# A change to a kernel

A Trainium2 kernel in raw Bass. Each change is traced through the code before it is run; then its result is given, and at the end why.

## The inputs

From the reference program:

~~~python
kernel_name = 'mk_dlrm_tower_d1_rec_r8_f150d3'
~~~

The reference program's inputs, by name, type and shape:

~~~text
dense_ctx: float32 [512, 16]
ids: int32 [512, 39]
tbl_0: float32 [12500, 16]
tbl_1: float32 [125000, 16]
tbl_2: float32 [1250, 16]
tbl_3: float32 [1000, 16]
tbl_4: float32 [1250, 16]
tbl_5: float32 [1000, 16]
tbl_6: float32 [12500, 16]
tbl_7: float32 [1250, 16]
tbl_8: float32 [1250, 16]
tbl_9: float32 [125000, 16]
tbl_10: float32 [1250, 16]
tbl_11: float32 [1000, 16]
tbl_12: float32 [125000, 16]
tbl_13: float32 [12500, 16]
tbl_14: float32 [125000, 16]
tbl_15: float32 [1250, 16]
tbl_16: float32 [125000, 16]
tbl_17: float32 [125000, 16]
tbl_18: float32 [1000, 16]
tbl_19: float32 [1000, 16]
tbl_20: float32 [125000, 16]
tbl_21: float32 [1000, 16]
tbl_22: float32 [1250, 16]
tbl_23: float32 [1250, 16]
tbl_24: float32 [125000, 16]
tbl_25: float32 [125000, 16]
tbl_26: float32 [1250, 16]
tbl_27: float32 [125000, 16]
tbl_28: float32 [1250, 16]
tbl_29: float32 [125000, 16]
tbl_30: float32 [1250, 16]
tbl_31: float32 [12500, 16]
tbl_32: float32 [12500, 16]
tbl_33: float32 [1250, 16]
tbl_34: float32 [1000, 16]
tbl_35: float32 [125000, 16]
tbl_36: float32 [1250, 16]
tbl_37: float32 [1250, 16]
tbl_38: float32 [12500, 16]
W_top1: float32 [272, 512]
b_top1: float32 [512]
W_top2: float32 [512, 256]
b_top2: float32 [256]
W_top3: float32 [256, 1]
L0_rec_W0: float32 [1521, 128]
L0_rec_W1: float32 [2496, 128]
L0_rec_W2: float32 [2496, 128]
L0_rec_b0: float32 [128]
L0_rec_b1: float32 [128]
L0_rec_b2: float32 [128]
~~~

## The kernel

This version passes the check below.

~~~python
from contextlib import ExitStack
import numpy as np
import concourse.bass as bass
from concourse import mybir
F32 = mybir.dt.float32
F32R = mybir.dt.float32r
I32 = mybir.dt.int32
ALU = mybir.AluOpType
ACT = mybir.ActivationFunctionType
AX = mybir.AxisListType
B, F, D = 512, 39, 16
S = 128
G = S // 2
CB = 32
N = CB * D
CH = B // CB
FG = 128 // CB
NG = -(-F // FG)
LAST = (F - (NG - 1) * FG) * CB
WRAP_G = 5
XROWS = F + WRAP_G * FG
R = F // 2 + 1
P0 = 3 * F
T0 = -(-R // 3)
K0_LAST = (R - 3 * (T0 - 1)) * F
T1 = -(-F // 2)
K1_LAST = (F - 2 * (T1 - 1)) * G
TH = T1 // 2
H1, H2 = 512, 256
ZD = 2 * S
DC = 16
TILES = [T0, T1, T1]
KLAST = [K0_LAST, K1_LAST, K1_LAST]
PLAN = [
    [("S", 0, 3), ("N", 3, 4)],
    [("S", 0, 3), ("N", 3, 4), ("S", 7, 3), ("N", 10, 4), ("S", 14, 3), ("N", 17, 3)],
    [("N", 19, 1), ("N", 17, 2), ("S", 10, 3), ("N", 13, 4), ("S", 0, 3), ("N", 3, 4), ("N", 7, 3)],
]
PE_ORDER = [[1, 0], [1, 0, 3, 2, 5, 4], [0, 1, 3, 2, 5, 6, 4]]
HALF_DONE = [None, 3, 4]
NMAX, SMAX = 4, 3
RING = {"N": 3, "S": 3}
PER_LAYER = {k: [sum(g[0] == k for g in p) for p in PLAN] for k in "NS"}
PER_CHUNK = {k: sum(v) for k, v in PER_LAYER.items()}
S_TILES = SMAX * PER_CHUNK["S"]
assert all(PER_CHUNK[k] % RING[k] == 0 for k in "NS") and CH % 2 == 0
assert all(sorted(t for _, a, n in p for t in range(a, a + n)) == list(range(TILES[l])) for l, p in enumerate(PLAN))
W_LOADS = sum(1 + (t + n == T1 and n > 1) for p in PLAN[1:] for _, t, n in p)
def first_group(kind, layer, c):
    n0, n1, n2 = PER_LAYER[kind]
    each = PER_CHUNK[kind]
    if layer == 1:
        return c * each + n0
    if layer == 2:
        return CH * each - n2 if isinstance(c, int) and c == CH - 1 else c * each + 2 * n0 + n1
    return 0 if isinstance(c, int) and c == 0 else c * each - n2
def group_number(layer, c, i):
    kind = PLAN[layer][i][0]
    at = sum(g[0] == kind for g in PLAN[layer][:i])
    number = first_group(kind, layer, c) + at
    slot = (number if isinstance(number, int) else first_group(kind, layer, 2) + at) % RING[kind]
    return number, slot
def s_weight(layer, i):
    return SMAX * (sum(PER_LAYER["S"][:layer]) + sum(g[0] == "S" for g in PLAN[layer][:i]))
def n_weight(layer, i):
    return sum(g[2] for g in PLAN[layer][:i] if g[0] == "N")
def run_steps(eng, step):
    step(0, 0, 0)
    step(1, 0, 0)
    step(0, 1, 1)
    with eng.Fori(0, CH - 2, 2) as c0:
        for u in range(2):
            step(2, c0 + u, u)
            step(1, c0 + (u + 1), (u + 1) % 2)
            step(0, c0 + (u + 2), u)
    step(2, CH - 2, 0)
    step(1, CH - 1, 1)
    step(2, CH - 1, 1)
def is_chunk(c, k):
    return isinstance(c, int) and c == k
def build(nc, tables, ids, offs, dense, w0a, w0b, w1, w2, wt1, wt2, cols, out):
    with ExitStack() as ctx:
        def sb(name, shape, dt=F32):
            return ctx.enter_context(nc.sbuf_tensor(name, shape, dt))
        def psum(name, shape):
            return ctx.enter_context(nc.psum_tensor(name, shape, F32))
        def sem(name):
            return ctx.enter_context(nc.semaphore(name))
        xt = nc.dram_tensor("xt_scratch", (CH, XROWS, N), F32, kind="Internal").ap()
        ids_sb = sb("ids_sb", [128, CH * NG], I32)
        offs_sb = sb("offs_sb", [128, NG], I32)
        idx_sb = sb("idx_sb", [128, 2, NG], I32)
        gath = sb("gath", [128, 2, NG, D])
        wn_sb = [sb(f"wn{l}", [128, sum(g[2] for g in PLAN[l] if g[0] == "N"), S]) for l in range(3)]
        wh_sb = sb("wh_sb", [128, S_TILES, S], F32R)
        wl_sb = sb("wl_sb", [128, S_TILES, S], F32R)
        cols_sb = sb("cols_sb", [128, 3 + H1 // 128 + 2 * (H2 // 128)])
        bias = cols_sb[:, 0:3]
        bt1_sb = cols_sb[:, 3:3 + H1 // 128]
        bt2_sb = cols_sb[:, 3 + H1 // 128:3 + (H1 + H2) // 128]
        wt3_sb = cols_sb[:, 3 + (H1 + H2) // 128:3 + (H1 + 2 * H2) // 128]
        base = sb("base", [128, N])
        rot = sb("rot", [128, T0, N])
        xlo = sb("xlo", [128, 2, TH, N])
        xhi = sb("xhi", [128, T1 - TH, N])
        zn = sb("zn", [128, RING["N"], NMAX, N])
        zs = sb("zs", [128, RING["S"], SMAX, N])
        zh = sb("zh", [128, RING["S"], SMAX, N], F32R)
        zl = sb("zl", [128, RING["S"], SMAX, N], F32R)
        direct = sb("direct", [128, 3, N])
        zt = sb("zt", [128, 4, B])
        y_sb = sb("y_sb", [1, B])
        w0a_sb = zn[:, 0, :, :].rearrange("p a (b s) -> p (a b) s", s=S)
        w0b_sb = zn[:, 1, :, :].rearrange("p a (b s) -> p (a b) s", s=S)
        wst = zs[:, 0:2, :, :].rearrange("p r a (b s) -> p (r a b) s", s=S)
        m1 = zn[:, 0, 0:H1 // 128, :]
        m2 = zn[:, 1, 0:H2 // 128, :]
        wt1_sb = rot[:, 0:4, :]
        wt2_sb = rot[:, 4:6, :].rearrange("p a (b n) -> p (a b) n", n=H2)
        acc = [psum(f"acc{i}", [128, N]) for i in range(3)]
        h_ps = [psum(f"h{i}", [128, N]) for i in range(2)]
        base_ps = psum("base_ps", [128, N])
        pm = [psum(f"pm{i}", [128, B]) for i in range(2)] + h_ps
        s_ids = sem("s_ids")
        s_idx = sem("s_idx")
        s_w0 = sem("s_w0")
        s_w0zero = sem("s_w0zero")
        s_fold = sem("s_fold")
        s_w = sem("s_w")
        s_wh = sem("s_wh")
        s_wl = sem("s_wl")
        s_cols = sem("s_cols")
        s_wt = sem("s_wt")
        s_gathered = [sem(f"s_gathered{i}") for i in range(2)]
        s_stored = [sem(f"s_stored{i}") for i in range(2)]
        s_rot = sem("s_rot")
        s_base = sem("s_base")
        s_xlo = [sem(f"s_xlo{i}") for i in range(2)]
        s_xhi = sem("s_xhi")
        s_ready = {"N": sem("s_nready"), "S": sem("s_sready")}
        s_used = {"N": sem("s_nused"), "S": sem("s_sused")}
        s_hi = sem("s_hi")
        s_lo = sem("s_lo")
        s_hready = [None, sem("s_hready1"), sem("s_hready2")]
        s_evac = [sem(f"s_evac{i}") for i in range(3)]
        s_summed = [sem(f"s_summed{i}") for i in range(3)]
        s_m1 = sem("s_m1")
        s_m1r = sem("s_m1r")
        s_m2 = sem("s_m2")
        s_m2r = sem("s_m2r")
        s_y = sem("s_y")
        s_yc = sem("s_yc")
        s_out = sem("s_out")
        def done(eng, layer, c, groups):
            kind = PLAN[layer][groups - 1][0]
            k = sum(g[0] == kind for g in PLAN[layer][:groups])
            eng.wait_ge(s_ready[kind], first_group(kind, layer, c) + k)
        block = ctx.enter_context(nc.Block())
        @block.gpsimd
        def _(pool):
            nc.gpsimd.memset(w0b_sb[0:64, 0, :], 0.0).then_inc(s_w0zero, 1)
            pool.wait_ge(s_ids, 32)
            def index(c, slot):
                nc.gpsimd.tensor_tensor(idx_sb[:, slot, :], ids_sb[:, bass.ds(c * NG, NG)], offs_sb[:, :],
                                        ALU.add).then_inc(s_idx, 1)
            def gather(slot, js):
                for j in js:
                    p = 128 if j < NG - 1 else LAST
                    nc.gpsimd.indirect_dma_start(
                        gath[0:p, slot, j, :], None, tables,
                        bass.IndirectOffsetOnAxis(ap=idx_sb[0:p, slot, j:j + 1], axis=0),
                    ).then_inc(s_gathered[slot], 16)
            def indexed(c):
                pool.wait_ge(s_idx, c + 1)
                pool.nop(nofuse=True)
            def low(layer, c, i):
                number, slot = group_number(layer, c, i)
                tiles = PLAN[layer][i][2]
                p = P0 if layer == 0 else 128
                pool.wait_ge(s_hi, number + 1)
                nc.gpsimd.tensor_tensor(zl[0:p, slot, 0:tiles, :], zs[0:p, slot, 0:tiles, :],
                                        zh[0:p, slot, 0:tiles, :].bitcast(F32), ALU.subtract).then_inc(s_lo, 1)
            def lows(layer, c):
                for i, g in enumerate(PLAN[layer]):
                    if g[0] == "S":
                        low(layer, c, i)
            def body(c, slot, stored):
                work = [(l, d, i) for l, d in ((2, 0), (1, 1), (0, 2)) for i, g in enumerate(PLAN[l]) if g[0] == "S"]
                per = -(-NG // (len(work) - 1))
                for k, (l, d, i) in enumerate(work):
                    low(l, c + d, i)
                    if stored is not None:
                        if k == 0:
                            pool.wait_ge(s_stored[slot], stored)
                            index(c + 3, slot)
                            indexed(c + 3)
                        gather(slot, range(k * per, min(NG, k * per + per)))
            for c in range(2):
                index(c, c)
                indexed(c)
                gather(c, range(NG))
            pool.wait_ge(s_stored[0], 48)
            index(2, 0)
            indexed(2)
            gather(0, range(NG))
            lows(0, 0)
            lows(1, 0)
            lows(0, 1)
            with pool.Fori(0, (CH - 4) // 2) as i:
                for u in range(2):
                    body(i * 2 + u, 1 - u, i * 48 + 48 * (u + 1))
            body(CH - 4, 1, 48 * ((CH - 4) // 2 + 1))
            body(CH - 3, 0, None)
            lows(2, CH - 2)
            lows(1, CH - 1)
            lows(2, CH - 1)
        @block.sync
        def _(sp):
            sp.dma_start(ids_sb[:, :], ids).then_inc(s_ids, 16)
            sp.dma_start(offs_sb[:, :], offs).then_inc(s_ids, 16)
            def store(c, slot, n):
                sp.wait_ge(s_gathered[slot], n * (16 * NG))
                g = gath[:, slot, :, :]
                m = (NG - 1) * FG
                sp.dma_start(xt[c, 0:m, :].rearrange("(j q) (b d) -> (q b) j d", q=FG, d=D),
                             g[:, 0:NG - 1, :]).then_inc(s_stored[slot], 16)
                sp.dma_start(xt[c, m:F, :].rearrange("q (b d) -> (q b) d", d=D),
                             g[0:LAST, NG - 1, :]).then_inc(s_stored[slot], 16)
                sp.dma_start(xt[c, F:XROWS, :].rearrange("(j q) (b d) -> (q b) j d", q=FG, d=D),
                             g[:, 0:WRAP_G, :]).then_inc(s_stored[slot], 16)
            def fields(c, first, dims):
                return bass.AP(tensor=xt.tensor, offset=c * (XROWS * N) + first * N,
                               ap=[[n * N, count] for n, count in dims] + [[1, N]])
            def load_rot(c):
                for j in range(3):
                    nt = (R - j + 2) // 3
                    sp.dma_start(base[j * F:(j + 1) * F, :], fields(c, 0, [[1, F]])).then_inc(s_rot, 16)
                    sp.dma_start(rot[j * F:(j + 1) * F, 0:nt, :],
                                 fields(c, j, [[1, F], [3, nt]])).then_inc(s_rot, 16)
            def load_x(c, dst, t0, t1, s):
                for half in range(2):
                    tn = t1 if half == 0 or t1 < T1 else F // 2
                    sp.dma_start(dst[half * G:(half + 1) * G, 0:tn - t0, :],
                                 fields(c, 2 * t0 + half, [[0, G], [2, tn - t0]])).then_inc(s, 16)
            def load_lo(c, slot):
                load_x(c, xlo[:, slot, :, :], 0, TH, s_xlo[slot])
            def load_hi(c):
                load_x(c, xhi[:, :, :], TH, T1, s_xhi)
            store(0, 0, 1)
            sp.wait_ge(s_stored[0], 48)
            load_rot(0)
            load_lo(0, 0)
            load_hi(0)
            store(1, 1, 1)
            sp.wait_ge(s_stored[1], 48)
            done(sp, 0, 0, len(PLAN[0]))
            load_rot(1)
            load_lo(1, 1)
            with sp.Fori(1, CH // 2) as i:
                for u in range(2):
                    c = i * 2 + u
                    store(c, u, i + 1)
                    sp.wait_ge(s_stored[u], i * 48 + 48)
                    done(sp, 0, c - 1, len(PLAN[0]))
                    load_rot(c)
                    done(sp, 2, c - 2, HALF_DONE[2])
                    load_hi(c - 1)
                    done(sp, 2, c - 2, len(PLAN[2]))
                    load_lo(c, u)
            done(sp, 2, CH - 2, HALF_DONE[2])
            load_hi(CH - 1)
            done(sp, 0, CH - 1, len(PLAN[0]))
            sp.dma_start(wt1_sb[G:128, 0, :], wt1[0:G, :]).then_inc(s_wt, 16)
            sp.dma_start(wt1_sb[G:128, 1, :], wt1[G:2 * G, :]).then_inc(s_wt, 16)
            sp.dma_start(wt1_sb[:, 2, :], wt1[2 * G:ZD, :]).then_inc(s_wt, 16)
            sp.dma_start(wt1_sb[0:DC, 3, :], wt1[ZD:ZD + DC, :]).then_inc(s_wt, 16)
            sp.dma_start(zt[0:DC, 3, :], dense).then_inc(s_wt, 16)
            sp.dma_start(wt2_sb, wt2.rearrange("(k p) n -> p k n", p=128)).then_inc(s_wt, 16)
            sp.wait_ge(s_yc, 1)
            sp.dma_start(out.rearrange("b o -> o b"), y_sb[:, :]).then_inc(s_out, 16)
            sp.wait_ge(s_out, 16)
        @block.vector
        def _(dve):
            dve.wait_ge(s_w0zero, 1)
            dve.wait_ge(s_w0, 80)
            for i, (kind, t0, n) in enumerate(PLAN[0]):
                dst, at = (wn_sb[0], n_weight(0, i)) if kind == "N" else (wst, s_weight(0, i))
                whole = n - (t0 + n == T0)
                nc.vector.tensor_tensor(dst[0:P0, at:at + whole, :], w0a_sb[0:P0, t0:t0 + whole, :],
                                        w0b_sb[0:P0, t0:t0 + whole, :], ALU.add).then_inc(s_fold, 1)
                if t0 + n == T0:
                    nc.vector.tensor_tensor(dst[0:K0_LAST, at + whole, :], w0a_sb[0:K0_LAST, T0 - 1, :],
                                            w0b_sb[0:K0_LAST, T0 - 1, :], ALU.add).then_inc(s_fold, 1)
            for l in range(3):
                a, b = SMAX * sum(PER_LAYER["S"][:l]), SMAX * sum(PER_LAYER["S"][:l + 1])
                p = P0 if l == 0 else 128
                dve.wait_ge(s_wh, l + 1)
                nc.vector.tensor_tensor(wl_sb[0:p, a:b, :], wst[0:p, a:b, :], wh_sb[0:p, a:b, :].bitcast(F32),
                                        ALU.subtract).then_inc(s_wl, 1)
            dve.wait_ge(s_wl, 3)
            def sum_over_d(layer, c, n):
                p0 = 0 if layer == 2 else G
                dve.wait_ge(s_evac[layer], n)
                nc.vector.tensor_reduce(
                    zt[p0:128, layer, bass.ds(c * CB, CB)],
                    direct[p0:128, layer, :].rearrange("p (b d) -> p b d", d=D),
                    AX.X, ALU.add).then_inc(s_summed[layer], 1)
            def x_tiles(layer, par, p, t, n):
                if layer == 0:
                    return rot[0:p, t:t + n, :]
                return xlo[0:p, par, t:t + n, :] if t < TH else xhi[0:p, t - TH:t - TH + n, :]
            def step(layer, c, par):
                for i, (kind, t0, n) in enumerate(PLAN[layer]):
                    number, slot = group_number(layer, c, i)
                    if not isinstance(number, int) or number >= RING[kind]:
                        dve.wait_ge(s_used["N"] if kind == "N" else s_lo, number - (RING[kind] - 1))
                    if i == 0 and layer == 0:
                        dve.wait_ge(s_rot, c * 96 + 96)
                        dve.wait_ge(s_base, c + 1)
                    if i == 0 and layer > 0:
                        dve.wait_ge(s_hready[layer], c + 1)
                    if i == 0 and layer == 1:
                        dve.wait_ge(s_xlo[par], (c - par) * 16 + 32)
                    if i == HALF_DONE[1] and layer == 1:
                        dve.wait_ge(s_xhi, c * 32 + 32)
                    other = base_ps if layer == 0 else h_ps[layer - 1]
                    p = P0 if layer == 0 else 128
                    z = zn if kind == "N" else zs
                    ragged = t0 + n == TILES[layer]
                    if n > ragged:
                        m = n - ragged
                        ins = nc.vector.tensor_tensor(z[0:p, slot, 0:m, :], x_tiles(layer, par, p, t0, m),
                                                      other[0:p, :].unsqueeze(1).broadcast_to([p, m, N]), ALU.mult)
                    if ragged:
                        k = KLAST[layer]
                        ins = nc.vector.tensor_tensor(z[0:k, slot, n - 1, :], x_tiles(layer, par, k, t0 + n - 1, 1)[:, 0, :],
                                                      other[0:k, :], ALU.mult)
                    ins.then_inc(s_ready[kind], 1)
                    if layer == 2 and i == 2:
                        sum_over_d(1, c, c + 1)
                    if layer == 1 and i == 2:
                        sum_over_d(0, c, c + 1)
                if layer == 0 and not isinstance(c, int):
                    sum_over_d(2, c - 2, c - 1)
                if layer == 2 and is_chunk(c, CH - 1):
                    sum_over_d(2, c - 1, c)
            run_steps(dve, step)
            sum_over_d(2, CH - 1, CH)
            dve.wait_ge(s_y, 1)
            nc.vector.tensor_copy(y_sb[:, :], acc[2][0:1, :]).then_inc(s_yc, 1)
        @block.tensor
        def _(pe):
            pe.wait_ge(s_fold, 1 + len(PLAN[0]))
            pe.wait_ge(s_wl, 3)
            def step(layer, c, par):
                if is_chunk(c, 0) and layer == 1:
                    pe.wait_ge(s_w, W_LOADS * 16)
                if layer < 2 and not is_chunk(c, 0):
                    pe.wait_ge(s_evac[layer], c)
                if layer == 0 and not isinstance(c, int):
                    pe.wait_ge(s_evac[2], c - 1)
                if layer == 2 and is_chunk(c, CH - 1):
                    pe.wait_ge(s_evac[2], c)
                out_ps = acc[layer][:, :]
                for o, i in enumerate(PE_ORDER[layer]):
                    kind, t0, n = PLAN[layer][i]
                    number, slot = group_number(layer, c, i)
                    pe.wait_ge(s_ready["N"] if kind == "N" else s_lo, number + 1)
                    for k in range(n):
                        t = t0 + k
                        p = (P0 if layer == 0 else 128) if t < TILES[layer] - 1 else KLAST[layer]
                        first, last = o == 0 and k == 0, o == len(PLAN[layer]) - 1 and k == n - 1
                        if kind == "N":
                            mm = nc.tensor.matmul(out_ps, wn_sb[layer][0:p, n_weight(layer, i) + k, :],
                                                  zn[0:p, slot, k, :], start=first, stop=last)
                        else:
                            a = s_weight(layer, i) + k
                            nc.tensor.matmul(out_ps, wl_sb[0:p, a, :], zh[0:p, slot, k, :], start=first, stop=False)
                            nc.tensor.matmul(out_ps, wh_sb[0:p, a, :], zl[0:p, slot, k, :], start=False, stop=False)
                            mm = nc.tensor.matmul(out_ps, wh_sb[0:p, a, :], zh[0:p, slot, k, :], start=False, stop=last)
                    mm.then_inc(s_used[kind], 1)
            run_steps(pe, step)
            pe.wait_ge(s_wt, 16 * 6)
            pe.wait_ge(s_cols, 16)
            pe.wait_ge(s_summed[0], CH)
            pe.wait_ge(s_summed[1], CH)
            for m in range(H1 // 128):
                ms = slice(m * 128, (m + 1) * 128)
                nc.tensor.matmul(pm[m][:, :], wt1_sb[0:DC, 3, ms], zt[0:DC, 3, :], start=True, stop=False)
                for k in range(2):
                    nc.tensor.matmul(pm[m][:, :], wt1_sb[G:128, k, ms], zt[G:128, k, :], start=False, stop=False)
            pe.wait_ge(s_summed[2], CH)
            for m in range(H1 // 128):
                nc.tensor.matmul(pm[m][:, :], wt1_sb[:, 2, m * 128:(m + 1) * 128], zt[:, 2, :],
                                 start=False, stop=True).then_inc(s_m1, 1)
            for k in range(H1 // 128):
                pe.wait_ge(s_m1r, k + 1)
                for m in range(H2 // 128):
                    mm = nc.tensor.matmul(acc[m][:, :], wt2_sb[:, k, m * 128:(m + 1) * 128], m1[:, k, :],
                                          start=(k == 0), stop=(k == H1 // 128 - 1))
                    if k == H1 // 128 - 1:
                        mm.then_inc(s_m2, 1)
            pe.wait_ge(s_evac[2], CH)
            for k in range(H2 // 128):
                pe.wait_ge(s_m2r, k + 1)
                mm = nc.tensor.matmul(acc[2][0:1, :], wt3_sb[:, k:k + 1], m2[:, k, :],
                                      start=(k == 0), stop=(k == H2 // 128 - 1))
            mm.then_inc(s_y, 1)
        @block.scalar
        def _(act):
            act.dma_start(w0a_sb[0:P0, 0:T0 - 1, :], w0a[0:P0 * (T0 - 1), :].rearrange("(t p) s -> p t s", p=P0)
                          ).then_inc(s_w0, 16)
            act.dma_start(w0a_sb[0:K0_LAST, T0 - 1, :], w0a[P0 * (T0 - 1):, :]).then_inc(s_w0, 16)
            act.wait_ge(s_w0zero, 1)
            act.dma_start(w0b_sb[F:P0, 0, :], w0b[0:2 * F, :]).then_inc(s_w0, 16)
            act.dma_start(w0b_sb[0:P0, 1:T0 - 1, :],
                          w0b[2 * F:2 * F + P0 * (T0 - 2), :].rearrange("(t p) s -> p t s", p=P0)
                          ).then_inc(s_w0, 16)
            act.dma_start(w0b_sb[0:K0_LAST, T0 - 1, :], w0b[2 * F + P0 * (T0 - 2):, :]).then_inc(s_w0, 16)
            for l, w in ((1, w1), (2, w2)):
                for i, (kind, t0, n) in enumerate(PLAN[l]):
                    dst, at = (wn_sb[l], n_weight(l, i)) if kind == "N" else (wst, s_weight(l, i))
                    whole = n - (t0 + n == T1)
                    if whole:
                        act.dma_start(dst[:, at:at + whole, :],
                                      w[t0 * 128:(t0 + whole) * 128, :].rearrange("(t p) s -> p t s", p=128)
                                      ).then_inc(s_w, 16)
                    if whole < n:
                        act.dma_start(dst[0:K1_LAST, at + whole, :], w[(T1 - 1) * 128:, :]).then_inc(s_w, 16)
            act.dma_start(cols_sb[:, :], cols).then_inc(s_cols, 16)
            for l in range(3):
                a, b = SMAX * sum(PER_LAYER["S"][:l]), SMAX * sum(PER_LAYER["S"][:l + 1])
                p = P0 if l == 0 else 128
                if l == 0:
                    act.wait_ge(s_fold, 1)
                else:
                    act.wait_ge(s_w, W_LOADS * 16)
                nc.scalar.copy(wh_sb[0:p, a:b, :], wst[0:p, a:b, :]).then_inc(s_wh, 1)
            act.wait_ge(s_cols, 16)
            def high(layer, c, groups):
                p = P0 if layer == 0 else 128
                for i in groups:
                    if PLAN[layer][i][0] == "S":
                        number, slot = group_number(layer, c, i)
                        n = PLAN[layer][i][2]
                        act.wait_ge(s_ready["S"], number + 1)
                        if not isinstance(number, int) or number >= RING["S"]:
                            act.wait_ge(s_used["S"], number - (RING["S"] - 1))
                        nc.scalar.copy(zh[0:p, slot, 0:n, :], zs[0:p, slot, 0:n, :]).then_inc(s_hi, 1)
            def copy_base(c):
                act.wait_ge(s_rot, c * 96 + 96)
                if not is_chunk(c, 0):
                    done(act, 0, c - 1, len(PLAN[0]))
                nc.scalar.copy(base_ps[0:P0, :], base[0:P0, :]).then_inc(s_base, 1)
            def finish(layer, c):
                for kind in "NS":
                    act.wait_ge(s_used[kind], first_group(kind, layer, c) + PER_LAYER[kind][layer])
                if layer < 2:
                    nc.scalar.activation(h_ps[layer][0:G, :], acc[layer][0:G, :], ACT.Relu,
                                         bias=bias[0:G, layer:layer + 1])
                    nc.scalar.activation(h_ps[layer][G:128, :], acc[layer][0:G, :], ACT.Relu,
                                         bias=bias[0:G, layer:layer + 1]).then_inc(s_hready[layer + 1], 1)
                    if not is_chunk(c, 0):
                        act.wait_ge(s_summed[layer], c)
                elif is_chunk(c, CH - 1):
                    act.wait_ge(s_summed[2], c)
                p0 = 0 if layer == 2 else G
                nc.scalar.activation(direct[p0:128, layer, :], acc[layer][p0:128, :], ACT.Relu,
                                     bias=bias[p0:128, layer:layer + 1]).then_inc(s_evac[layer], 1)
            def step(layer, c, par):
                s_at = [i for i, g in enumerate(PLAN[layer]) if g[0] == "S"]
                if layer == 0:
                    if isinstance(c, int):
                        copy_base(c)
                    high(0, c, s_at)
                    if not is_chunk(c, 0):
                        finish(1, c - 1)
                        if not isinstance(c, int):
                            act.wait_ge(s_summed[2], c - 1)
                elif layer == 1:
                    if is_chunk(c, 0):
                        finish(0, c)
                        high(1, c, s_at)
                    else:
                        high(1, c, s_at[:1])
                        finish(2, c - 1)
                        if not is_chunk(c, CH - 1):
                            copy_base(c + 1)
                        high(1, c, s_at[1:])
                else:
                    if is_chunk(c, CH - 1):
                        finish(1, c)
                        high(2, c, s_at)
                        finish(2, c)
                    else:
                        high(2, c, s_at[:1])
                        finish(0, c + 1)
                        high(2, c, s_at[1:])
            run_steps(act, step)
            for m in range(H1 // 128):
                act.wait_ge(s_m1, m + 1)
                nc.scalar.activation(m1[:, m, :], pm[m][:, :], ACT.Relu, bias=bt1_sb[:, m:m + 1]).then_inc(s_m1r, 1)
            for m in range(H2 // 128):
                act.wait_ge(s_m2, m + 1)
                nc.scalar.activation(m2[:, m, :], acc[m][:, :], ACT.Relu, bias=bt2_sb[:, m:m + 1]).then_inc(s_m2r, 1)
def kernel(**inputs):
    import concourse.bacc as bacc
    from concourse.bass_utils import run_bass_kernel_spmd
    tables = [np.asarray(inputs[f"tbl_{f}"]) for f in range(F)]
    starts = np.cumsum([0] + [t.shape[0] for t in tables[:-1]]).astype(np.int32)
    ids = np.zeros((NG * FG, B), np.int32)
    ids[0:F] = np.asarray(inputs["ids"]).T
    offs = np.zeros((NG * FG, B), np.int32)
    offs[0:F] = starts[:, None]
    def spread(a):
        return np.ascontiguousarray(a.reshape(NG, FG, CH, CB).transpose(1, 3, 2, 0).reshape(128, CH * NG))
    g = np.arange(F)
    w0 = np.asarray(inputs["L0_rec_W0"]).reshape(F, F, S)
    w0a = np.concatenate([w0[g, (g + r) % F] for r in range(R)])
    w0b = np.concatenate([w0[(g + r) % F, g] for r in range(1, R)])
    arrays = {
        "tables": np.concatenate(tables), "ids": spread(ids), "offs": spread(offs)[:, 0:NG].copy(),
        "dense": np.ascontiguousarray(np.asarray(inputs["dense_ctx"]).T),
        "w0a": w0a, "w0b": w0b,
        "w1": np.asarray(inputs["L0_rec_W1"]), "w2": np.asarray(inputs["L0_rec_W2"]),
        "wt1": np.asarray(inputs["W_top1"]), "wt2": np.asarray(inputs["W_top2"]),
        "cols": np.ascontiguousarray(np.concatenate(
            [np.asarray(inputs[n]).reshape(-1, 128) for n in
             ("L0_rec_b0", "L0_rec_b1", "L0_rec_b2", "b_top1", "b_top2", "W_top3")]).T),
    }
    nc = bacc.Bacc("TRN2", target_bir_lowering=False, num_devices=1)
    args = [nc.dram_tensor(n, a.shape, mybir.dt.from_np(a.dtype), kind="ExternalInput").ap() for n, a in arrays.items()]
    out = nc.dram_tensor("out", (B, 1), F32, kind="ExternalOutput").ap()
    build(nc, *args, out)
    return run_bass_kernel_spmd(nc, [arrays], core_ids=[0]).results[0]["out"]
~~~

## The check

Each version is built for the chip and then run in the instruction-level simulator with its race detector on. The run must end, and the outputs must be finite and agree with the reference within bounds. A version can fail by a data race, a semaphore race, a deadlock, NaN or inf, wrong values, a read of memory that it has not written, or a refusal by the build. The simulator fills memory that was never written with NaN and refuses most reads of bytes that still belong to an earlier tile. The race detector takes semaphore waits and drains, with what follows from them, as order. Queue order serves between TensorE's matmuls and transposes, except in the row-tile case below; on another engine it does not order a compute instruction's write after an earlier compute instruction's read, whatever the distance. It also counts as data races, when nothing orders them, two engines on one PSUM bank and 32-partition quadrant, reads included; two matmuls from different row tiles of one tiling mode into one bank and quadrant; and two Pool instructions in which different Q7 cores both read or both write the same 16 partitions, the cores being counted from each operand's start partition. A wait on an engine's compute instruction covers its earlier compute instructions. Most reads of SBUF or PSUM bytes last written under another tensor's name are refused, padding included.

## Change 1, to the kernel above

~~~diff
--- before.py
+++ after.py
@@ -32,20 +32,23 @@
 TILES = [T0, T1, T1]
 KLAST = [K0_LAST, K1_LAST, K1_LAST]
 PLAN = [
-    [("S", 0, 3), ("N", 3, 4)],
-    [("S", 0, 3), ("N", 3, 4), ("S", 7, 3), ("N", 10, 4), ("S", 14, 3), ("N", 17, 3)],
-    [("N", 19, 1), ("N", 17, 2), ("S", 10, 3), ("N", 13, 4), ("S", 0, 3), ("N", 3, 4), ("N", 7, 3)],
+    [("S", 0, 3), ("S", 3, 2), ("N", 5, 2)],
+    [("S", 0, 3), ("N", 3, 4), ("S", 7, 3), ("D", 10, 2), ("S", 14, 3), ("D", 12, 2), ("N", 17, 3)],
+    [("N", 19, 1), ("N", 17, 2), ("D", 13, 2), ("S", 10, 3), ("D", 15, 2), ("S", 0, 3), ("S", 3, 2), ("S", 5, 2),
+     ("N", 7, 3)],
 ]
-PE_ORDER = [[1, 0], [1, 0, 3, 2, 5, 4], [0, 1, 3, 2, 5, 6, 4]]
-HALF_DONE = [None, 3, 4]
-NMAX, SMAX = 4, 3
-RING = {"N": 3, "S": 3}
-PER_LAYER = {k: [sum(g[0] == k for g in p) for p in PLAN] for k in "NS"}
+PE_ORDER = [[2, 0, 1], [1, 0, 3, 2, 5, 6, 4], [0, 1, 2, 3, 4, 5, 8, 6, 7]]
+HALF_DONE = [None, 3, 5]
+MOST = {"N": 4, "S": 3, "D": 2}
+RING = {"N": 2, "S": 3, "D": 2}
+ZS_RING = 3
+PER_LAYER = {k: [sum(g[0] == k for g in p) for p in PLAN] for k in "NSD"}
 PER_CHUNK = {k: sum(v) for k, v in PER_LAYER.items()}
-S_TILES = SMAX * PER_CHUNK["S"]
-assert all(PER_CHUNK[k] % RING[k] == 0 for k in "NS") and CH % 2 == 0
+SPLIT_AT = [sum(n for p in PLAN[:l] for kind, _, n in p if kind != "N") for l in range(4)]
+assert all(PER_CHUNK[k] % RING[k] == 0 for k in "NSD") and RING["S"] % ZS_RING == 0 and CH % 2 == 0
 assert all(sorted(t for _, a, n in p for t in range(a, a + n)) == list(range(TILES[l])) for l, p in enumerate(PLAN))
 W_LOADS = sum(1 + (t + n == T1 and n > 1) for p in PLAN[1:] for _, t, n in p)
+FOLDS = sum(1 + (t + n == T0 and n > 1) for _, t, n in PLAN[0])
 def first_group(kind, layer, c):
     n0, n1, n2 = PER_LAYER[kind]
     each = PER_CHUNK[kind]
@@ -61,7 +64,7 @@
     slot = (number if isinstance(number, int) else first_group(kind, layer, 2) + at) % RING[kind]
     return number, slot
 def s_weight(layer, i):
-    return SMAX * (sum(PER_LAYER["S"][:layer]) + sum(g[0] == "S" for g in PLAN[layer][:i]))
+    return SPLIT_AT[layer] + sum(g[2] for g in PLAN[layer][:i] if g[0] != "N")
 def n_weight(layer, i):
     return sum(g[2] for g in PLAN[layer][:i] if g[0] == "N")
 def run_steps(eng, step):
@@ -76,6 +79,7 @@
     step(2, CH - 2, 0)
     step(1, CH - 1, 1)
     step(2, CH - 1, 1)
+DIRECT = [(slice(G, 128), 0), (slice(0, G), 0), (slice(0, 128), 1)]
 def is_chunk(c, k):
     return isinstance(c, int) and c == k
 def build(nc, tables, ids, offs, dense, w0a, w0b, w1, w2, wt1, wt2, cols, out):
@@ -92,8 +96,8 @@
         idx_sb = sb("idx_sb", [128, 2, NG], I32)
         gath = sb("gath", [128, 2, NG, D])
         wn_sb = [sb(f"wn{l}", [128, sum(g[2] for g in PLAN[l] if g[0] == "N"), S]) for l in range(3)]
-        wh_sb = sb("wh_sb", [128, S_TILES, S], F32R)
-        wl_sb = sb("wl_sb", [128, S_TILES, S], F32R)
+        wh_sb = sb("wh_sb", [128, SPLIT_AT[3], S], F32R)
+        wl_sb = sb("wl_sb", [128, SPLIT_AT[3], S], F32R)
         cols_sb = sb("cols_sb", [128, 3 + H1 // 128 + 2 * (H2 // 128)])
         bias = cols_sb[:, 0:3]
         bt1_sb = cols_sb[:, 3:3 + H1 // 128]
@@ -103,24 +107,25 @@
         rot = sb("rot", [128, T0, N])
         xlo = sb("xlo", [128, 2, TH, N])
         xhi = sb("xhi", [128, T1 - TH, N])
-        zn = sb("zn", [128, RING["N"], NMAX, N])
-        zs = sb("zs", [128, RING["S"], SMAX, N])
-        zh = sb("zh", [128, RING["S"], SMAX, N], F32R)
-        zl = sb("zl", [128, RING["S"], SMAX, N], F32R)
-        direct = sb("direct", [128, 3, N])
-        zt = sb("zt", [128, 4, B])
-        y_sb = sb("y_sb", [1, B])
+        zn = sb("zn", [128, RING["N"], MOST["N"], N])
+        zs = sb("zs", [128, ZS_RING, MOST["S"], N])
+        zh = {k: sb(f"zh_{k}", [128, RING[k], MOST[k], N], F32R) for k in "SD"}
+        zl = {k: sb(f"zl_{k}", [128, RING[k], MOST[k], N], F32R) for k in "SD"}
+        direct = sb("direct", [128, 2, N])
+        zt = sb("zt", [128, 3, B])
         w0a_sb = zn[:, 0, :, :].rearrange("p a (b s) -> p (a b) s", s=S)
         w0b_sb = zn[:, 1, :, :].rearrange("p a (b s) -> p (a b) s", s=S)
-        wst = zs[:, 0:2, :, :].rearrange("p r a (b s) -> p (r a b) s", s=S)
+        wst = xlo[:, 1, :, :].rearrange("p a (b s) -> p (a b) s", s=S)
         m1 = zn[:, 0, 0:H1 // 128, :]
         m2 = zn[:, 1, 0:H2 // 128, :]
-        wt1_sb = rot[:, 0:4, :]
-        wt2_sb = rot[:, 4:6, :].rearrange("p a (b n) -> p (a b) n", n=H2)
+        y_sb = zn[0:1, 1, 2, :]
+        wt1_sb = rot[:, 0:3, :]
+        wt2_sb = rot[:, 3:5, :].rearrange("p a (b n) -> p (a b) n", n=H2)
         acc = [psum(f"acc{i}", [128, N]) for i in range(3)]
         h_ps = [psum(f"h{i}", [128, N]) for i in range(2)]
         base_ps = psum("base_ps", [128, N])
-        pm = [psum(f"pm{i}", [128, B]) for i in range(2)] + h_ps
+        zd_ps = psum("zd_ps", [128, MOST["D"], N])
+        pm = [zd_ps[:, 0, :], zd_ps[:, 1, :], h_ps[0][:, :], h_ps[1][:, :]]
         s_ids = sem("s_ids")
         s_idx = sem("s_idx")
         s_w0 = sem("s_w0")
@@ -137,10 +142,10 @@
         s_base = sem("s_base")
         s_xlo = [sem(f"s_xlo{i}") for i in range(2)]
         s_xhi = sem("s_xhi")
-        s_ready = {"N": sem("s_nready"), "S": sem("s_sready")}
-        s_used = {"N": sem("s_nused"), "S": sem("s_sused")}
-        s_hi = sem("s_hi")
-        s_lo = sem("s_lo")
+        s_ready = {k: sem(f"s_ready_{k}") for k in "NSD"}
+        s_used = {k: sem(f"s_used_{k}") for k in "NSD"}
+        s_hi = {k: sem(f"s_hi_{k}") for k in "SD"}
+        s_lo = {k: sem(f"s_lo_{k}") for k in "SD"}
         s_hready = [None, sem("s_hready1"), sem("s_hready2")]
         s_evac = [sem(f"s_evac{i}") for i in range(3)]
         s_summed = [sem(f"s_summed{i}") for i in range(3)]
@@ -177,9 +182,10 @@
                 number, slot = group_number(layer, c, i)
                 tiles = PLAN[layer][i][2]
                 p = P0 if layer == 0 else 128
-                pool.wait_ge(s_hi, number + 1)
-                nc.gpsimd.tensor_tensor(zl[0:p, slot, 0:tiles, :], zs[0:p, slot, 0:tiles, :],
-                                        zh[0:p, slot, 0:tiles, :].bitcast(F32), ALU.subtract).then_inc(s_lo, 1)
+                pool.wait_ge(s_hi["S"], number + 1)
+                nc.gpsimd.tensor_tensor(zl["S"][0:p, slot, 0:tiles, :], zs[0:p, slot % ZS_RING, 0:tiles, :],
+                                        zh["S"][0:p, slot, 0:tiles, :].bitcast(F32),
+                                        ALU.subtract).then_inc(s_lo["S"], 1)
             def lows(layer, c):
                 for i, g in enumerate(PLAN[layer]):
                     if g[0] == "S":
@@ -271,13 +277,13 @@
             load_hi(CH - 1)
             done(sp, 0, CH - 1, len(PLAN[0]))
             sp.dma_start(wt1_sb[G:128, 0, :], wt1[0:G, :]).then_inc(s_wt, 16)
-            sp.dma_start(wt1_sb[G:128, 1, :], wt1[G:2 * G, :]).then_inc(s_wt, 16)
-            sp.dma_start(wt1_sb[:, 2, :], wt1[2 * G:ZD, :]).then_inc(s_wt, 16)
-            sp.dma_start(wt1_sb[0:DC, 3, :], wt1[ZD:ZD + DC, :]).then_inc(s_wt, 16)
-            sp.dma_start(zt[0:DC, 3, :], dense).then_inc(s_wt, 16)
+            sp.dma_start(wt1_sb[0:G, 0, :], wt1[G:2 * G, :]).then_inc(s_wt, 16)
+            sp.dma_start(wt1_sb[:, 1, :], wt1[2 * G:ZD, :]).then_inc(s_wt, 16)
+            sp.dma_start(wt1_sb[0:DC, 2, :], wt1[ZD:ZD + DC, :]).then_inc(s_wt, 16)
+            sp.dma_start(zt[0:DC, 2, :], dense).then_inc(s_wt, 16)
             sp.dma_start(wt2_sb, wt2.rearrange("(k p) n -> p k n", p=128)).then_inc(s_wt, 16)
             sp.wait_ge(s_yc, 1)
-            sp.dma_start(out.rearrange("b o -> o b"), y_sb[:, :]).then_inc(s_out, 16)
+            sp.dma_start(out.rearrange("b o -> o b"), y_sb).then_inc(s_out, 16)
             sp.wait_ge(s_out, 16)
         @block.vector
         def _(dve):
@@ -286,25 +292,31 @@
             for i, (kind, t0, n) in enumerate(PLAN[0]):
                 dst, at = (wn_sb[0], n_weight(0, i)) if kind == "N" else (wst, s_weight(0, i))
                 whole = n - (t0 + n == T0)
-                nc.vector.tensor_tensor(dst[0:P0, at:at + whole, :], w0a_sb[0:P0, t0:t0 + whole, :],
-                                        w0b_sb[0:P0, t0:t0 + whole, :], ALU.add).then_inc(s_fold, 1)
-                if t0 + n == T0:
+                if whole:
+                    nc.vector.tensor_tensor(dst[0:P0, at:at + whole, :], w0a_sb[0:P0, t0:t0 + whole, :],
+                                            w0b_sb[0:P0, t0:t0 + whole, :], ALU.add).then_inc(s_fold, 1)
+                if whole < n:
                     nc.vector.tensor_tensor(dst[0:K0_LAST, at + whole, :], w0a_sb[0:K0_LAST, T0 - 1, :],
                                             w0b_sb[0:K0_LAST, T0 - 1, :], ALU.add).then_inc(s_fold, 1)
             for l in range(3):
-                a, b = SMAX * sum(PER_LAYER["S"][:l]), SMAX * sum(PER_LAYER["S"][:l + 1])
+                a, b = SPLIT_AT[l:l + 2]
                 p = P0 if l == 0 else 128
                 dve.wait_ge(s_wh, l + 1)
                 nc.vector.tensor_tensor(wl_sb[0:p, a:b, :], wst[0:p, a:b, :], wh_sb[0:p, a:b, :].bitcast(F32),
                                         ALU.subtract).then_inc(s_wl, 1)
-            dve.wait_ge(s_wl, 3)
             def sum_over_d(layer, c, n):
-                p0 = 0 if layer == 2 else G
+                rows, at = DIRECT[layer]
                 dve.wait_ge(s_evac[layer], n)
                 nc.vector.tensor_reduce(
-                    zt[p0:128, layer, bass.ds(c * CB, CB)],
-                    direct[p0:128, layer, :].rearrange("p (b d) -> p b d", d=D),
+                    zt[rows, at, bass.ds(c * CB, CB)],
+                    direct[rows, at, :].rearrange("p (b d) -> p b d", d=D),
                     AX.X, ALU.add).then_inc(s_summed[layer], 1)
+            def low(layer, c, i):
+                number, slot = group_number(layer, c, i)
+                n = PLAN[layer][i][2]
+                dve.wait_ge(s_hi["D"], number + 1)
+                nc.vector.tensor_tensor(zl["D"][:, slot, 0:n, :], zd_ps[:, 0:n, :],
+                                        zh["D"][:, slot, 0:n, :].bitcast(F32), ALU.subtract).then_inc(s_lo["D"], 1)
             def x_tiles(layer, par, p, t, n):
                 if layer == 0:
                     return rot[0:p, t:t + n, :]
@@ -312,8 +324,10 @@
             def step(layer, c, par):
                 for i, (kind, t0, n) in enumerate(PLAN[layer]):
                     number, slot = group_number(layer, c, i)
-                    if not isinstance(number, int) or number >= RING[kind]:
-                        dve.wait_ge(s_used["N"] if kind == "N" else s_lo, number - (RING[kind] - 1))
+                    if kind == "N" and (not isinstance(number, int) or number >= RING["N"]):
+                        dve.wait_ge(s_used["N"], number - (RING["N"] - 1))
+                    if kind == "S" and (not isinstance(number, int) or number >= ZS_RING):
+                        dve.wait_ge(s_lo["S"], number - (ZS_RING - 1))
                     if i == 0 and layer == 0:
                         dve.wait_ge(s_rot, c * 96 + 96)
                         dve.wait_ge(s_base, c + 1)
@@ -325,17 +339,19 @@
                         dve.wait_ge(s_xhi, c * 32 + 32)
                     other = base_ps if layer == 0 else h_ps[layer - 1]
                     p = P0 if layer == 0 else 128
-                    z = zn if kind == "N" else zs
+                    z = {"N": zn[:, slot, :, :], "S": zs[:, slot % ZS_RING, :, :], "D": zd_ps[:, :, :]}[kind]
                     ragged = t0 + n == TILES[layer]
                     if n > ragged:
                         m = n - ragged
-                        ins = nc.vector.tensor_tensor(z[0:p, slot, 0:m, :], x_tiles(layer, par, p, t0, m),
+                        ins = nc.vector.tensor_tensor(z[0:p, 0:m, :], x_tiles(layer, par, p, t0, m),
                                                       other[0:p, :].unsqueeze(1).broadcast_to([p, m, N]), ALU.mult)
                     if ragged:
                         k = KLAST[layer]
-                        ins = nc.vector.tensor_tensor(z[0:k, slot, n - 1, :], x_tiles(layer, par, k, t0 + n - 1, 1)[:, 0, :],
+                        ins = nc.vector.tensor_tensor(z[0:k, n - 1, :], x_tiles(layer, par, k, t0 + n - 1, 1)[:, 0, :],
                                                       other[0:k, :], ALU.mult)
                     ins.then_inc(s_ready[kind], 1)
+                    if i > 0 and PLAN[layer][i - 1][0] == "D":
+                        low(layer, c, i - 1)
                     if layer == 2 and i == 2:
                         sum_over_d(1, c, c + 1)
                     if layer == 1 and i == 2:
@@ -347,10 +363,10 @@
             run_steps(dve, step)
             sum_over_d(2, CH - 1, CH)
             dve.wait_ge(s_y, 1)
-            nc.vector.tensor_copy(y_sb[:, :], acc[2][0:1, :]).then_inc(s_yc, 1)
+            nc.vector.tensor_copy(y_sb, acc[2][0:1, :]).then_inc(s_yc, 1)
         @block.tensor
         def _(pe):
-            pe.wait_ge(s_fold, 1 + len(PLAN[0]))
+            pe.wait_ge(s_fold, FOLDS)
             pe.wait_ge(s_wl, 3)
             def step(layer, c, par):
                 if is_chunk(c, 0) and layer == 1:
@@ -365,7 +381,7 @@
                 for o, i in enumerate(PE_ORDER[layer]):
                     kind, t0, n = PLAN[layer][i]
                     number, slot = group_number(layer, c, i)
-                    pe.wait_ge(s_ready["N"] if kind == "N" else s_lo, number + 1)
+                    pe.wait_ge(s_ready["N"] if kind == "N" else s_lo[kind], number + 1)
                     for k in range(n):
                         t = t0 + k
                         p = (P0 if layer == 0 else 128) if t < TILES[layer] - 1 else KLAST[layer]
@@ -375,9 +391,9 @@
                                                   zn[0:p, slot, k, :], start=first, stop=last)
                         else:
                             a = s_weight(layer, i) + k
-                            nc.tensor.matmul(out_ps, wl_sb[0:p, a, :], zh[0:p, slot, k, :], start=first, stop=False)
-                            nc.tensor.matmul(out_ps, wh_sb[0:p, a, :], zl[0:p, slot, k, :], start=False, stop=False)
-                            mm = nc.tensor.matmul(out_ps, wh_sb[0:p, a, :], zh[0:p, slot, k, :], start=False, stop=last)
+                            nc.tensor.matmul(out_ps, wl_sb[0:p, a, :], zh[kind][0:p, slot, k, :], start=first, stop=False)
+                            nc.tensor.matmul(out_ps, wh_sb[0:p, a, :], zl[kind][0:p, slot, k, :], start=False, stop=False)
+                            mm = nc.tensor.matmul(out_ps, wh_sb[0:p, a, :], zh[kind][0:p, slot, k, :], start=False, stop=last)
                     mm.then_inc(s_used[kind], 1)
             run_steps(pe, step)
             pe.wait_ge(s_wt, 16 * 6)
@@ -386,12 +402,11 @@
             pe.wait_ge(s_summed[1], CH)
             for m in range(H1 // 128):
                 ms = slice(m * 128, (m + 1) * 128)
-                nc.tensor.matmul(pm[m][:, :], wt1_sb[0:DC, 3, ms], zt[0:DC, 3, :], start=True, stop=False)
-                for k in range(2):
-                    nc.tensor.matmul(pm[m][:, :], wt1_sb[G:128, k, ms], zt[G:128, k, :], start=False, stop=False)
+                nc.tensor.matmul(pm[m], wt1_sb[0:DC, 2, ms], zt[0:DC, 2, :], start=True, stop=False)
+                nc.tensor.matmul(pm[m], wt1_sb[:, 0, ms], zt[:, 0, :], start=False, stop=False)
             pe.wait_ge(s_summed[2], CH)
             for m in range(H1 // 128):
-                nc.tensor.matmul(pm[m][:, :], wt1_sb[:, 2, m * 128:(m + 1) * 128], zt[:, 2, :],
+                nc.tensor.matmul(pm[m], wt1_sb[:, 1, m * 128:(m + 1) * 128], zt[:, 1, :],
                                  start=False, stop=True).then_inc(s_m1, 1)
             for k in range(H1 // 128):
                 pe.wait_ge(s_m1r, k + 1)
@@ -429,10 +444,10 @@
                         act.dma_start(dst[0:K1_LAST, at + whole, :], w[(T1 - 1) * 128:, :]).then_inc(s_w, 16)
             act.dma_start(cols_sb[:, :], cols).then_inc(s_cols, 16)
             for l in range(3):
-                a, b = SMAX * sum(PER_LAYER["S"][:l]), SMAX * sum(PER_LAYER["S"][:l + 1])
+                a, b = SPLIT_AT[l:l + 2]
                 p = P0 if l == 0 else 128
                 if l == 0:
-                    act.wait_ge(s_fold, 1)
+                    act.wait_ge(s_fold, FOLDS)
                 else:
                     act.wait_ge(s_w, W_LOADS * 16)
                 nc.scalar.copy(wh_sb[0:p, a:b, :], wst[0:p, a:b, :]).then_inc(s_wh, 1)
@@ -440,21 +455,21 @@
             def high(layer, c, groups):
                 p = P0 if layer == 0 else 128
                 for i in groups:
-                    if PLAN[layer][i][0] == "S":
-                        number, slot = group_number(layer, c, i)
-                        n = PLAN[layer][i][2]
-                        act.wait_ge(s_ready["S"], number + 1)
-                        if not isinstance(number, int) or number >= RING["S"]:
-                            act.wait_ge(s_used["S"], number - (RING["S"] - 1))
-                        nc.scalar.copy(zh[0:p, slot, 0:n, :], zs[0:p, slot, 0:n, :]).then_inc(s_hi, 1)
+                    kind, _, n = PLAN[layer][i]
+                    number, slot = group_number(layer, c, i)
+                    act.wait_ge(s_ready[kind], number + 1)
+                    if not isinstance(number, int) or number >= RING[kind]:
+                        act.wait_ge(s_used[kind], number - (RING[kind] - 1))
+                    z = zs[0:p, slot % ZS_RING, 0:n, :] if kind == "S" else zd_ps[0:p, 0:n, :]
+                    nc.scalar.copy(zh[kind][0:p, slot, 0:n, :], z).then_inc(s_hi[kind], 1)
             def copy_base(c):
                 act.wait_ge(s_rot, c * 96 + 96)
                 if not is_chunk(c, 0):
                     done(act, 0, c - 1, len(PLAN[0]))
                 nc.scalar.copy(base_ps[0:P0, :], base[0:P0, :]).then_inc(s_base, 1)
             def finish(layer, c):
-                for kind in "NS":
-                    act.wait_ge(s_used[kind], first_group(kind, layer, c) + PER_LAYER[kind][layer])
+                kind = PLAN[layer][PE_ORDER[layer][-1]][0]
+                act.wait_ge(s_used[kind], first_group(kind, layer, c) + PER_LAYER[kind][layer])
                 if layer < 2:
                     nc.scalar.activation(h_ps[layer][0:G, :], acc[layer][0:G, :], ACT.Relu,
                                          bias=bias[0:G, layer:layer + 1])
@@ -465,10 +480,11 @@
                 elif is_chunk(c, CH - 1):
                     act.wait_ge(s_summed[2], c)
                 p0 = 0 if layer == 2 else G
-                nc.scalar.activation(direct[p0:128, layer, :], acc[layer][p0:128, :], ACT.Relu,
+                rows, at = DIRECT[layer]
+                nc.scalar.activation(direct[rows, at, :], acc[layer][p0:128, :], ACT.Relu,
                                      bias=bias[p0:128, layer:layer + 1]).then_inc(s_evac[layer], 1)
             def step(layer, c, par):
-                s_at = [i for i, g in enumerate(PLAN[layer]) if g[0] == "S"]
+                s_at = [i for i, g in enumerate(PLAN[layer]) if g[0] != "N"]
                 if layer == 0:
                     if isinstance(c, int):
                         copy_base(c)
@@ -499,7 +515,7 @@
             run_steps(act, step)
             for m in range(H1 // 128):
                 act.wait_ge(s_m1, m + 1)
-                nc.scalar.activation(m1[:, m, :], pm[m][:, :], ACT.Relu, bias=bt1_sb[:, m:m + 1]).then_inc(s_m1r, 1)
+                nc.scalar.activation(m1[:, m, :], pm[m], ACT.Relu, bias=bt1_sb[:, m:m + 1]).then_inc(s_m1r, 1)
             for m in range(H2 // 128):
                 act.wait_ge(s_m2, m + 1)
                 nc.scalar.activation(m2[:, m, :], acc[m][:, :], ACT.Relu, bias=bt2_sb[:, m:m + 1]).then_inc(s_m2r, 1)
~~~

### Trace

1. Hunks in order.
- Constants: new kind "D" in `PLAN`, `PE_ORDER`, `HALF_DONE`, `MOST`, `RING = {"N": 2, "S": 3, "D": 2}`, `ZS_RING`, `SPLIT_AT`, `FOLDS`.
- `s_weight` uses packed offsets; `DIRECT` maps layers to rows and a plane of `direct` and `zt`.
- SBUF: `wh_sb`/`wl_sb` resized; `zn` shrinks; `zh`/`zl` become one pair per kind; `direct` has 2 planes, `zt` 3; `wst` moves to `xlo` slot 1; `y_sb` moves into `zn`.
- PSUM: `zd_ps` of two banks replaces the two private `pm` banks.
- Semaphores: `s_ready`, `s_used`, `s_hi`, `s_lo` per kind.
- Pool `low` takes the S semaphores only.
- SP: top weights repacked. DVE: fold guard, `dve.wait_ge(s_wl, 3)` removed, new `low` for D.
- PE: per-kind waits, merged top matmul. ACT: `high` covers D, `finish` waits on one kind.

2. Sizes: R = 20, P0 = 117, T0 = 7, K0_LAST = 78, T1 = 20, K1_LAST = 64, TH = 10, CH = 16, NG = 10. Per layer, N is 1/2/3, S is 2/3/4 and D is 0/2/2, so per chunk 6, 9 and 4, divisible by 2, 3 and 2. The tile lists cover 0..6, 0..19 and 0..19. The asserts hold.

3. Is numbering sound for D? The step order gives layer 1 chunk 1 the start 0 + 2 + 0 + 2 = 4, and `c * each + n0` is 4. Layer 2 chunk 15 gives 64 - 2 = 62, which is 32 layer 1 groups plus 30 earlier layer 2 groups. For a middle trip, layer 2 chunk 6 gives 24 + 2 = 26, matching 14 + 12. PE takes D as 3, 5 and 2, 4, S as 0, 2, 4 and 3, 5, 6, 7, N as 1, 6 and 0, 1, 8. Every kind stays ascending.

4. Fold counts: the groups give 1, 1 and 2 instructions, so `FOLDS` is 4. `W_LOADS` is 8 for layer 1 and 9 for layer 2 (group ("N", 19, 1) makes one load), 17 in all, as issued.

5. `wst` in `xlo[:, 1]` has 40 tiles of 128 columns; `SPLIT_AT` is [0, 5, 18, 32]. Can `load_lo(1, 1)` overwrite it early? It follows `done(sp, 0, 0, len(PLAN[0]))`, an N ready increment by DVE issued after the three `wl_sb` subtractions, and those waited on `s_wh`. A wait on an engine's compute instruction covers its earlier compute instructions, so reads by ACT and DVE are finished. The bytes are written under the name `xlo`.

6. Does removing `dve.wait_ge(s_wl, 3)` expose `zn` or `zs`? The fold reads `zn` slots 0 and 1. ACT now waits `act.wait_ge(s_fold, FOLDS)` before `s_wh`, and DVE waits for `s_wh` before its first product, so the fold reads are ordered. `zs` no longer holds weights.

7. `xhi` reuse: `HALF_DONE[2]` = 5, and groups 0 to 4 are 19, 17, 13, 10, 15, all in `xhi`. `done` picks D with k = 2, the group 4 increment. Layer 1 waits `s_xhi` at group 3, its first tile of 10 or more. No group crosses tile 10.

8. `finish` waits only on S. The last entries of `PE_ORDER` are groups 1, 4 and 7, all S. TensorE matmuls complete in program order, so the last covers the rest.

9. Does D deadlock? Layer 1: DVE writes group 3 into `zd_ps`, writes group 4 into `zs`, then `low` waits `s_hi["D"]` ≥ 1. ACT's `high` follows plan order, with group 2 before 3. Group 2 is S number 4, requiring `s_used["S"]` ≥ 2, that is layer 0's groups. Group 4's `zs` wait is `s_lo["S"]` ≥ 3 for number 5, from layer 1's first S; Pool serves it. For group 6 (N number 2), DVE wants `s_used["N"]` ≥ 1. All of these are earlier in plan order; no cycle appears.

10. Is `zd_ps` safely reused? In layer 1 chunk 0, `low(1, 0, 3)` reads it at i = 4:
`nc.vector.tensor_tensor(zl["D"][:, slot, 0:n, :], zd_ps[:, 0:n, :], ...)`.
At i = 5, kind "D", neither `if kind == "N"` nor `if kind == "S"` applies, and `i == 0` and `HALF_DONE` do not either. The next DVE instruction therefore writes `zd_ps[0:128, 0:2, :]`. ACT's read is ordered through `s_hi["D"]`, but DVE's own read is covered by no wait: `s_lo["D"]` is awaited only by PE, and DVE waits on nothing from PE in between. By the check, DVE queue order does not order a write after an earlier read. Layer 2 repeats this with groups 2 and 4. This is a race on every schedule, if the build gets that far.

11. `zl["D"]` reuse closes: ACT waits `s_used["D"]` before `zh`, and DVE follows through `s_hi["D"]`. The product reads one PSUM operand (`h_ps`) and `low` reads one (`zd_ps`), legal for VectorE, and the output is 4-byte.

12. PSUM: acc 3, h 2, base 1, `zd_ps` 2, total 8 banks. Each D tile is 2048 bytes, one bank. It fits.

13. SBUF per partition, in bytes:
- `ids_sb` 640, `offs_sb` 40, `idx_sb` 80, `gath` 1280: 2040.
- `wn`: 2 + 7 + 6 = 15 tiles × 512 = 7680: 9720.
- `wh_sb`, `wl_sb`: 32 × 512 each = 32768: 42488.
- `cols_sb` 11 × 4 = 44: 42532. `base` 2048: 44580. `rot` 7 × 2048 = 14336: 58916.
- `xlo` 40960: 99876. `xhi` 20480: 120356.
- `zn` 2 × 4 × 2048 = 16384: 136740. `zs` 18432: 155172.
- `zh` 18432 + 8192 = 26624: 181796. `zl` 26624: 208420.
- `direct` 4096: 212516. `zt` 6144: 218660.

14. The limit: the Trainium skill's SBUF page gives 224 KiB active less a 16 KiB descriptor scratch, about 208 KiB or 212992 bytes. The new total is 5668 above it, before padding. Does the same sum clear the earlier kernel? Its changed parts are `wn` 12800, weights 18432, `zn` 24576, `zh` and `zl` 36864, `direct` 6144, `zt` 8192 and `y_sb` 2048. With the unchanged 98340 the total is 207396, under 212992. Growth is +14336 in split weights and +16384 in D rings; the savings are 5120 + 8192 + 2048 + 2048 + 2048. The net is +11264, giving 218660 again. All tensors are entered into one `ExitStack` and live together, so nothing is reclaimed. The kernel issues Pool indirect DMAs, which use the descriptor ring, so the scratch is needed.

15. The top MLP closes: `wt1_sb[0:G, 0]` takes rows 64 to 127 and pairs with `zt[0:G, 0]`, the layer 1 sums through `DIRECT[1]`. `y_sb` at `zn[0:1, 1, 2, :]` avoids `m2`, which occupies tiles 0 and 1.

16. Ranking: the SBUF overflow is met first, while tensors are allocated in the build. The unordered `zd_ps` read and write on DVE would be met next, as a data race, if the allocator had room beyond 208 KiB. The forecast is a refusal for space, with the race as the second possibility.

Verdict before the run: the build refuses it (chance of passing: 3 in 100).

### Result

The version was refused by the build.

~~~text
AssertionError: ran out of SBUF while allocating tensor zt (dt.float32[128, 3, 512]); need 6144B, have 256B (base=229088, top=229344)
  line 550, in kernel: build(nc, *args, out)
  line 115, in build: zt = sb("zt", [128, 3, B])
  line 88, in sb: return ctx.enter_context(nc.sbuf_tensor(name, shape, dt))
~~~

## Trying a fix

Steps 13 and 14 found this overflow: `zt` needs 6144 bytes where 256 remain (229344 less 229088), so 5888 are missing. One slot in the D ring frees 8192. Step 10's `zd_ps` race, hidden behind it, needs a DVE wait on `s_lo["D"]`.

~~~diff
--- before.py
+++ after.py
@@ -41,5 +41,5 @@
 HALF_DONE = [None, 3, 5]
 MOST = {"N": 4, "S": 3, "D": 2}
-RING = {"N": 2, "S": 3, "D": 2}
+RING = {"N": 2, "S": 3, "D": 1}
 ZS_RING = 3
 PER_LAYER = {k: [sum(g[0] == k for g in p) for p in PLAN] for k in "NSD"}
@@ -329,4 +329,6 @@
                     if kind == "S" and (not isinstance(number, int) or number >= ZS_RING):
                         dve.wait_ge(s_lo["S"], number - (ZS_RING - 1))
+                    if kind == "D" and (not isinstance(number, int) or number >= 1):
+                        dve.wait_ge(s_lo["D"], number)
                     if i == 0 and layer == 0:
                         dve.wait_ge(s_rot, c * 96 + 96)
~~~

`zh_D` and `zl_D` drop to 4096 bytes each, so `zt` should end at 227040, below 229344. The new DVE wait counts subtractions already queued before it. The risk is a cycle: ACT's second D copy now waits for PE to use the first. PE takes D groups in plan order and that first group needs only earlier products and one later S product, so no cycle appears. An unseen race remains possible. Chance of passing: 85 in 100.

The patched version was refused by the build.

~~~text
IndexError: index 2 for dimension 1 is out of range [0, 2) for [128, 2, 4, 512]. Note bass does not support negative indexing.
  line 288, in build: @block.vector
  line 365, in _: run_steps(dve, step)
  line 72, in run_steps: step(1, 0, 0)
  line 344, in step: z = {"N": zn[:, slot, :, :], "S": zs[:, slot % ZS_RING, :, :], "D": zd_ps[:, :, :]}[kind]
~~~

### A second try, on top of the first

The first try's cause held: every tensor now fits, and a fault that the refusal hid shows. The message rejects index 2 in dimension 1 of `zn`, whose shape is [128, 2, 4, 512] since the change set the N ring to 2. In `step(1, 0, 0)`, layer 0 has used S numbers 0 and 1, so group 0 is S number 2 with slot 2 of 3. The dictionary that change 1 wrote for `z` builds all three views before `[kind]` selects one, so an S slot indexes `zn` too. The repair builds only the chosen view. A conditional expression does that and leaves every ring as it is; the tensor block's `zn` read and ACT's choice in `high` already sit behind a test of the kind.

~~~diff
--- before.py
+++ after.py
@@ -342,5 +342,8 @@
                     other = base_ps if layer == 0 else h_ps[layer - 1]
                     p = P0 if layer == 0 else 128
-                    z = {"N": zn[:, slot, :, :], "S": zs[:, slot % ZS_RING, :, :], "D": zd_ps[:, :, :]}[kind]
+                    if kind == "N":
+                        z = zn[:, slot, :, :]
+                    else:
+                        z = zs[:, slot % ZS_RING, :, :] if kind == "S" else zd_ps[:, :, :]
                     ragged = t0 + n == TILES[layer]
                     if n > ragged:
~~~

Each kind now indexes only its own buffer: N slots stay below 2, S slots below 3, and `zd_ps` takes no slot. Selected views are unchanged, so no wait, count or space total moves. The remaining risk lies in what the build had not reached: the rest of the vector block, the tensor and scalar blocks, and then the simulator's verdict on the D ring of one and its new wait. Both were followed without a cycle or an unordered access. Chance of passing: 86 in 100.

The patched version passed the check.

The run confirms that the three repairs together pass the check; it was not run on a chip. The patch cures the fault. It gives up the D ring's second slot: ACT's next D copy now waits until the tensor engine has used the previous one. No run tested the wait on `s_lo["D"]` alone, so the race that step 10 names is argued and not shown. The check found nothing else to mend.

## Why change 1 failed

Tensors entered into one `ExitStack` stay allocated together, so their padded sum and the DMA scratch that the Trainium skill's SBUF page describes must fit the partition. The earlier kernel's shapes summed to 209444, and the change adds a net 9216. A second rule: a Python dictionary display evaluates every value. The earlier `z` only chose a tensor, and both rings had 3 slots.

On a chip. The build refuses this version, so no program exists and nothing reaches a chip.

The trace in hindsight. Steps 13 and 14 decided it: the sum 218660 recounts correctly, and the message confirms that space runs out, at `zt`.

The trace missed the second refusal. It follows the slots of each kind, but not that the dictionary for `z` indexes `zn` with an S slot. Step 16's "would be met next, as a data race" is therefore false: the build stops at that index first.

Step 9 is false in two numbers. "Group 2 is S number 4, requiring `s_used["S"]` ≥ 2": `first_group` gives layer 1 chunk 0 the start 2, so group 2 is number 3 and requires ≥ 1. "`s_lo["S"]` ≥ 3 for number 5": group 4 is number 4 and waits for ≥ 2, which layer 0's two S groups supply.

Step 14 miscounts the earlier kernel: its `wn` tensors hold 4 + 11 + 14 = 29 tiles, 14848 bytes and not 12800. Its total is therefore 209444 and not 207396, the saving in `wn` is 7168 and not 5120, and the net is +9216 and not +11264. The earlier kernel still lies under 212992, so the verdict stands.

Step 10's unordered `zd_ps` read and rewrite on DVE never reached the simulator. The patched version orders them with `dve.wait_ge(s_lo["D"], number)`.

To carry over. When a change adds or enlarges SBUF tensors, add up in bytes every SBUF shape that is live at the same time, with the 16 KiB DMA scratch and padding, against 224 KiB per partition. When the rings differ in length, check that each slot indexes only its own ring, in the unselected values of a dictionary display too.
